# A change to a kernel

A Trainium2 kernel in raw Bass. Each change is traced through the code before it is run; then its result is given, and at the end why.

## The inputs

The reference program's inputs, by name, type and shape:

~~~text
L0_attn_x: float32 [8, 512, 256]
L0_attn_ln_gamma: float32 [256]
L0_attn_ln_beta: float32 [256]
L0_attn_W_in: float32 [1024, 256]
L0_attn_conv_w: float32 [512, 1, 4]
L0_attn_conv_b: float32 [512]
L0_attn_W_out: float32 [256, 512]
L0_attn_A: float32 [16, 16]
L0_attn_Bm: float32 [16, 512]
L0_attn_Cm: float32 [16, 512]
L0_ffn_w1: float32 [8, 256, 1024]
L0_ffn_b1: float32 [8, 1024]
L0_ffn_w2: float32 [8, 1024, 256]
L0_ffn_b2: float32 [8, 256]
L0_ffn_wr: float32 [256, 8]
L0_ffn_br: float32 [8]
L0_c: float32 [8, 256]
L0_wmod: float32 [256, 1536]
~~~

## The kernel

This version passes the check below. Parts that the changes do not touch are left out, as marked.

~~~python
from contextlib import ExitStack
import concourse.bass as bass
from concourse import mybir
F32 = mybir.dt.float32
F32R = mybir.dt.float32r
BF16 = mybir.dt.bfloat16
I32 = mybir.dt.int32
ALU = mybir.AluOpType
ACT = mybir.ActivationFunctionType
AX = mybir.AxisListType
P = 128
EPS = 1e-5
class Step:
    TURN = 1
    def __init__(self, turns, plus):
        self.turns, self.plus = turns, plus
        self.place = plus % self.TURN
        self.turn = turns + plus // self.TURN if plus >= self.TURN else turns
        self.n = turns * self.TURN + plus
    def __add__(self, k):
        return type(self)(self.turns, self.plus + k)
class Batch(Step):
    TURN = 2
class Tile(Step):
    TURN = 4
def bcast(ap, axis, n):
    ap = ap.unsqueeze(axis)
    shape = list(ap.shape)
    shape[axis] = n
    return ap.to_broadcast(shape)
def adaln_mamba_moe(nc, x, gamma, beta, W_in, W_inT, conv_w, conv_b, W_outT, A, AT, BmT, Cm,
                    w1, b1, w2, b2, wr, br, cT, wmod, out):
    B, L, D = x.shape
    T = B * L
    DI = W_outT.shape[0]
    NS = A.shape[0]
    E, _, FF = w1.shape
    KD = D // P
    KC = DI // P
    KF = FF // P
    JT = L // P
    NT = T // P
    CH = P // NS
    NC = L // CH
    LEVELS = NC.bit_length() - 1
    TAPS = conv_w.shape[2]
    SLOTS = (T - E) // P + E
    NM = wmod.shape[1] // D
    GB = (NM - 1) * D
    WE = KD * FF
    FAR = 2 * T
    table = nc.dram_tensor("token_rows", [T, 3 * D], F32).ap()
    mod_dram = nc.dram_tensor("mod_rows", [B, NM * D], F32).ap()
    gb_dram = nc.dram_tensor("gb_rows", [B, D], F32).ap()
    bias_dram = nc.dram_tensor("bias_parts", [3, E * (FF + D)], BF16).ap()
    ctx = ExitStack()
    with ctx:
        def sb(name, shape, dt=F32):
            return ctx.enter_context(nc.sbuf_tensor(name, shape, dt))
        def sem(name):
            return ctx.enter_context(nc.semaphore(name))
        raw = sb("raw", [P, 2, WE + KF * D])
        stage = sb("stage", [P, WE + KF * D])
        w_parts = sb("w_parts", [P, 2, 2, WE + KF * D], F32R)
# ... lines 65 to 112 left out
        cm_t = raw[:, 1, 0:DI]
        w_ga = raw[:, 1, DI + 2 * L:DI + 2 * L + KC * D].rearrange("p (k n) -> p k n", k=KC)
        v_sb = raw[0:NS, 1, DI:DI + L]
        spread = raw[:, 1, DI + L:DI + 2 * L]
        wmod_sb = raw[:, 0, 0:KD * NM * D].rearrange("p (k n) -> p k n", k=KD)
        wx_nat = raw[:, 0, KD * NM * D:4096].rearrange("p (k d) -> p k d", k=KC)
        mod_sb = xh[0:B, :, :, :].rearrange("p a j d -> p (a j d)")[:, 0:NM * D]
        sgn = y_sb[0:B, 0, :]
        silc = y_sb[:, 1, 0:2 * KD * B].rearrange("p (s k b) -> p s k b", s=2, k=KD)
        bmT = y_sb[:, 3, 0:KC * NS].rearrange("p (k s) -> p k s", k=KC)
        NB = E * (FF + D) // P
# ... lines 124 to 132 left out
        r_cmp = h2T.rearrange("p k t -> p (k t)")[:, 256:576]
        after_hot = mods[:, 3 * NT * SLOTS:]
        small = after_hot[:, 0:10 * NT].rearrange("p (v t) -> p v t", v=10)
        r_m1, r_mv, r_m2, r_dif, r_gate, r_slot, r_lo, r_hi = (small[:, i, :] for i in range(8))
        r_int = small[:, 8, :].bitcast(I32)
        r_int2 = small[:, 9, :].bitcast(I32)
        r_cnt2 = sb("r_cnt2", [P, 2])
        r_e = sb("r_e", [P, 6, E + 1])
        hot_lo = [y_sb[:, :, :].rearrange("p k t -> p (k t)").rearrange("p (t m) -> p t m", m=P),
                  xh[:, :, :, :].rearrange("p a j d -> p (a j d)").rearrange("p (t m) -> p t m", m=P)]
        hot_hi = mods[:, 0:NT * SLOTS].rearrange("p (t k) -> p t k", t=NT)
        hot_val = mods[:, NT * SLOTS:3 * NT * SLOTS].rearrange("p (t v k) -> p t v k", t=NT, v=2)
        inv = after_hot[:, 320:398].rearrange("p (v k) -> p v k", v=2)
        idx_f = after_hot[:, 398:476].rearrange("p (v k) -> p v k", v=2)
        idx_i = after_hot[:, 476:554].bitcast(I32).rearrange("p (v k) -> p v k", v=2)
        tile_tab = sb("tile_tab", [1, 4, SLOTS], I32)
        EXPERT, PLACE, OTHER, PART = range(4)
        ek_f = sb("ek_f", [1, 2, SLOTS])
        idx_k = sb("idx_k", [P, Tile.TURN, 2], I32)
        bias = proj[0:3, :].bitcast(BF16)
        bias1 = bias[:, 0:E * FF].rearrange("p (e n) -> p e n", e=E)
        bias2 = bias[:, E * FF:E * (FF + D)].rearrange("p (e n) -> p e n", e=E)
        rows = mods[:, 0:Tile.TURN * 3 * D].rearrange("p (b n) -> p b n", b=Tile.TURN)
        hid = xh[:, :, :, :].rearrange("p a j d -> p a (j d)")
        res = rec[:, 0:2, :].rearrange("p a (b d) -> p (a b) d", b=2)
        banks = [ctx.enter_context(nc.psum_tensor(f"bank{i}", [P, 512], F32)) for i in range(8)]
        ROT, ROTN = 2, 4
        OUT0 = 6
        TR = (0, 7)
        rot = [banks[ROT + i][:, :] for i in range(ROTN)]
        state_ps = banks[1]
        ld_w, ld_small, ld_wmod = sem("ld_w"), sem("ld_small"), sem("ld_wmod")
        ld_x = [sem(f"ld_x{i}") for i in range(2)]
        ld_mp = [sem(f"ld_mp{i}") for i in range(2)]
        ld_cm = sem("ld_cm")
        ld_stage, ld_raw, w_hi, w_lo = sem("ld_stage"), sem("ld_raw"), sem("w_hi"), sem("w_lo")
        st_mod, st_bias, st_rec = sem("st_mod"), sem("st_bias"), sem("st_rec")
        ld_bias = sem("ld_bias")
# ... lines 171 to 186 left out
        ro_d, ro_p, ro_a = sem("ro_d"), sem("ro_p"), sem("ro_a")
        idx_done = sem("idx_done")
        got = [sem(f"got{i}") for i in range(Tile.TURN)]
        put = [sem(f"put{i}") for i in range(Tile.TURN)]
        t1_ps, hT_hi, hT_lo = sem("t1_ps"), sem("hT_hi"), sem("hT_lo")
        f1_ps, hid_done = sem("f1_ps"), sem("hid_done")
        t2_ps, hidT_hi, hidT_lo, f2_ps = sem("t2_ps"), sem("hidT_hi"), sem("hidT_lo"), sem("f2_ps")
        gated, res_done = sem("gated"), sem("res_done")
        def batches(eng, step):
            step(Batch(0, 0), first=True, last=False)
            with eng.Fori(0, B // 2 - 1) as r:
                step(Batch(r, 1), first=False, last=False)
                step(Batch(r, 2), first=False, last=False)
            step(Batch(B // 2 - 1, 1), first=False, last=True)
        def tiles(eng, step):
            turns = (SLOTS - 1) // Tile.TURN
            with eng.Fori(0, turns) as r:
                for p in range(1, Tile.TURN + 1):
                    step(Tile(r, 0) + p)
            for k in range(turns * Tile.TURN + 1, SLOTS):
                step(Tile(0, 0) + k)
        def is_last(k):
            return isinstance(k.n, int) and k.n == SLOTS - 1
        FIRST_TILE, LAST_TILE = Tile(0, 0), Tile(0, 0) + (SLOTS - 1)
        def hold(eng, s, value):
            eng.wait_ge(s, value)
            eng.sem_inc(held, 1)
        def load_expert(eng, dst, e, done):
            eng.dma_start(dst[:, 0:WE].rearrange("p (k n) -> p k n", k=KD),
                          w1[e].rearrange("(k p) n -> p k n", p=P)).then_inc(done, 16)
            eng.dma_start(dst[:, WE:].rearrange("p (k n) -> p k n", k=KF),
                          w2[e].rearrange("(k p) n -> p k n", p=P)).then_inc(done, 16)
        def at(ap, i):
            return ap[:, bass.ds(i, 1)].rearrange("p o n -> p (o n)")
        def lookup(eng, what, k):
            return eng.value_load(tile_tab[0:1, what, bass.ds(k.n, 1)], min_val=0, max_val=(E - 1 if what == EXPERT else 1))
        AHEAD = 1
        def start_ahead(eng, *sems):
            for s in sems:
                eng.sem_inc(s, AHEAD)
        MOD_READY = 15
        BIAS_READY = 20
        POWERS_READY = 35
        N_CONST = 24
        NORM = 10
        NORM_H = NORM + 2
        HOT_READY, DIFF_READY, CNTB_READY, LO_READY, INDEX_READY = 5, 8, 11, 33, 47
        SCAN = LEVELS + 4
        block = ctx.enter_context(nc.Block())
        @block.sync
        def _(sp):
            x_v = x.rearrange("b (j p) d -> b p j d", p=P)
            start_ahead(sp, st_rec)
            def load_in(b):
                sp.dma_start(x_sb[:, b.place], x_v[b.n]).then_inc(ld_x[b.place], 16)
            def load_mod_in(b):
                sp.dma_start(mod_in[:, b.place].rearrange("p v d -> p (v d)"),
                             mod_dram[b.n, 0:3 * D].partition_broadcast(P)).then_inc(ld_x[b.place], 16)
            def load_mod_post(b):
                sp.dma_start(mod_post[:, b.place].rearrange("p v d -> p (v d)"),
                             mod_dram[b.n, 3 * D:GB].partition_broadcast(P)).then_inc(ld_mp[b.place], 16)
            def store_rows(b):
                sp.wait_ge(h2_done, 2 * JT * b.n + 2 * JT)
                sp.dma_start(table.rearrange("(b j p) n -> b p j n", p=P, j=JT)[b.n, :, :, 0:2 * D],
                             rec[:, :, :]).then_inc(st_rec, 16)
# ... lines 252 to 277 left out
            for b in (Batch(0, 0), Batch(0, 1)):
                load_mod_in(b)
                load_mod_post(b)
            sp.wait_ge(w_lo, 2)
            load_expert(sp, stage[:, :], 1, ld_stage)
            for b in range(B):
# ... lines 284 to 287 left out
            def step(i, first, last):
                if first:
                    return
                if not last:
                    sp.wait_ge(xh_done, 2 * i.n)
                    sp.wait_ge(w_ga_done, i.n)
                    load_in(i + 1)
                    load_mod_in(i + 1)
                store_rows(i + -1)
                if not last:
                    load_mod_post(i + 1)
# ... lines 299 to 305 left out
            for e in range(3, E):
                sp.wait_ge(ld_raw, 32 * (e - 2))
                if e >= 4:
                    sp.wait_ge(w_lo, 2 * (e - 1))
                load_expert(sp, raw[:, e % 2], e, ld_raw)
        @block.scalar
        def _(act):
# ... lines 313 to 316 left out
            def first_hi(e):
                act.wait_ge(ld_stage, 32 * (e + 1))
                for h in range(2):
                    act.activation(w_parts[:, e, 0, h * WE:(h + 1) * WE], stage[:, h * WE:(h + 1) * WE],
                                   ACT.Copy).then_inc(w_hi, 1)
            first_hi(0)
            act.wait_ge(ld_small, 16 * 12)
            def trans_out(b):
                for k in range(KD):
                    act.wait_ge(xn_trans, KD * b.n + k + 1)
                    act.activation(xnT[:, k, :], banks[TR[k]][:, :], ACT.Identity, bias=gb_col[:, 1, k:k + 1],
                                   scale=gb_col[:, 0, k:k + 1]).then_inc(xnT_done, 1)
            def v_out(b):
                act.wait_ge(v_ps, b.n + 1)
                act.activation(v_sb, banks[TR[1]][0:NS, :], ACT.Copy).then_inc(v_done, 1)
            def h2_out(b):
                for k in range(KD):
                    act.wait_ge(h2_trans, AHEAD + KD * b.n + k + 1)
                    act.activation(h2T[:, k, :], banks[TR[k]][:, :], ACT.Copy).then_inc(h2T_done, 1)
            def normalize(b, first):
                if not first:
                    act.wait_ge(xn_trans, KD * b.n)
                act.wait_ge(norm_h, NORM_H * (b.n + 1))
                for j in range(JT):
                    act.activation(xn_sb[:, j, :], h_sb[:, j, :], ACT.Identity, bias=shift_h[:, 1, j:j + 1],
                                   scale=mr[:, 1, 1, j:j + 1]).then_inc(xn_done, 1)
# ... lines 343 to 345 left out
            def step(i, first, last):
# ... lines 347 to 351 left out
                for j in range(KC):
                    if j == 2 and not last:
                        normalize(i + 1, False)
                    act.wait_ge(xz_ps, 2 * KC * i.n + KC + j + 1)
                    act.activation(conv[:, j, :], rot[j], ACT.Identity, bias=cb[:, j:j + 1],
# ... lines 357 to 370 left out
            h2_out(Batch(B // 2 - 1, 1))
            act.wait_ge(ro_d, DIFF_READY)
            act.activation(r_gate, r_dif, ACT.Sigmoid).then_inc(ro_a, 1)
            def gelu(k):
                for h in range(2):
                    if not k is FIRST_TILE:
                        act.wait_ge(t2_ps, AHEAD + 2 * (k + -1).n)
                    act.wait_ge(f1_ps, 2 * k.n + h + 1)
                    act.activation(hid[:, k.place % 2, 512 * h:512 * h + 512], banks[1 + 2 * (k.place % 2) + h][:, :],
                                   ACT.Gelu).then_inc(hid_done, 1)
            def hT_out(k):
                act.wait_ge(t1_ps, k.n + 1)
                act.activation(hT[:, k.place % 2, 0, :], banks[0][:, 0:D], ACT.Copy).then_inc(hT_hi, 1)
            def hidT_out(k):
                for h in range(2):
                    act.wait_ge(t2_ps, AHEAD + 2 * k.n + h + 1)
                    act.activation(hidT[:, 0, 512 * h:512 * h + 512], banks[5 + h][:, :], ACT.Copy).then_inc(hidT_hi, 1)
            def part(k):
                with act.If(lookup(act, PART, k) > 0):
                    e, other = lookup(act, EXPERT, k), lookup(act, OTHER, k)
                    act.wait_ge(f2_ps, k.n)
                    act.wait_ge(ld_raw, 32 * e)
                    for h in range(2):
                        act.activation(at(w_parts[:, :, 0, h * WE:(h + 1) * WE], other),
                                       at(raw[:, :, h * WE:(h + 1) * WE], other), ACT.Copy).then_inc(w_hi, 1)
            hT_out(FIRST_TILE)
            hT_out(FIRST_TILE + 1)
            gelu(FIRST_TILE)
            def tile(k):
                hidT_out(k + -1)
                if not is_last(k):
                    hT_out(k + 1)
                gelu(k)
                part(k)
            tiles(act, tile)
            hidT_out(LAST_TILE)
        @block.gpsimd
        def _(pool):
            made = [0]
            def const(ins):
                made[0] += 1
                ins.then_inc(cst, 1)
                pool.wait_ge(cst, made[0])
            const(pool.memset(powers[:, 0, (CH + 1) * NS:], 0.0))
            const(pool.memset(own_row[:, :], 1.0))
            const(pool.affine_select(out=own_row[:, :], in_=own_row[:, :], compare_op=ALU.is_ge, fill=0.0,
                                     base=-NS * (CH - 1), pattern=[[NS, CH]], channel_multiplier=1))
            const(pool.affine_select(out=own_row[:, :], in_=own_row[:, :], compare_op=ALU.is_ge, fill=0.0,
                                     base=NS * CH - 1, pattern=[[-NS, CH]], channel_multiplier=-1))
# ... lines 420 to 434 left out
            for dst, pattern, base, mult in ((iota, [[1, P]], 0, 0), (tok1, [[P, NT]], 1, 1),
                                             (rev, [[-1, E]], E, 0), (k128, [[P, NT]], 0, 0)):
                const(pool.iota(dst[:, :], pattern=pattern, base=base, channel_multiplier=mult,
                                allow_small_or_imprecise_dtypes=True))
            const(pool.memset(r_e[:, 0, E:E + 1], float(T)))
            assert made[0] == N_CONST
# ... lines 441 to 444 left out
                def op(o, a, b_, f):
                    steps[0] += 1
                    pool.tensor_tensor(o, a, b_, f).then_inc(sem, 1)
                def so_far():
                    pool.wait_ge(sem, total * b.n + steps[0])
# ... lines 450 to 471 left out
            def norms_in(b):
                norm(b, stat[:, 0], mr[:, 0], stats_x, norm_x)
                norm(b, stat[:, 1], mr[:, 1], stats_h, norm_h, NORM_H)
            def residual(b, first):
                pool.wait_ge(ld_x[b.place], 32 * (b.turn + 1))
                pool.wait_ge(h_done, 2 * JT * b.n + 2 * JT)
                if not first:
                    pool.wait_ge(x1_done, 2 * (b + -1).n)
                pool.tensor_tensor(xh[:, b.place], h_sb, bcast(mod_in[:, b.place, 2, :], 1, JT),
                                   ALU.mult).then_inc(xh_done, 1)
                pool.wait_ge(xh_done, 2 * b.n + 1)
                pool.tensor_tensor(xh[:, b.place], xh[:, b.place], x_sb[:, b.place],
                                   ALU.add).then_inc(xh_done, 1)
            def first_lo(e):
                for h in range(2):
                    pool.wait_ge(w_hi, 2 * e + h + 1)
                    pool.tensor_tensor(w_parts[:, e, 1, h * WE:(h + 1) * WE], stage[:, h * WE:(h + 1) * WE],
                                       w_parts[:, e, 0, h * WE:(h + 1) * WE].bitcast(F32),
                                       ALU.subtract).then_inc(w_lo, 1)
            first_lo(0)
            norms_in(Batch(0, 0))
            pool.wait_ge(ld_w, 32)
            residual(Batch(0, 0), True)
            def step(i, first, last):
                if not last:
# ... lines 497 to 502 left out
                                   ALU.mult).then_inc(w_ga_done, 1)
                if not last:
                    residual(i + 1, first)
                for j in range(KC):
                    pool.wait_ge(zg_done, KC * i.n + j + 1)
                    pool.wait_ge(t_done, KC * i.n + j + 1)
                    pool.tensor_tensor(y_sb[:, j, :], conv[:, j, :], zg[:, j, :],
                                       ALU.mult).then_inc(y_done, 1)
                if first:
                    first_lo(1)
            batches(pool, step)
            norm(Batch(B // 2 - 1, 1), stat_c, mr[:, 2], stats_p, norm_p)
            pool.wait_ge(st_rec, AHEAD + 16 * B)
            pool.wait_ge(st_mod, 16 * (2 + B))
            pool.wait_ge(ro_d, INDEX_READY)
            def gather(k):
                pool.tensor_copy(idx_k[:, k.place, :],
                                 idx_i[:, :, bass.ds(k.n, 1)].rearrange("p v o -> p (v o)")).then_inc(idx_done, 1)
                hold(pool, idx_done, k.n + 1)
                pool.indirect_dma_start(
                    out=rows[:, k.place, :], out_offset=None, in_=table,
                    in_offset=bass.IndirectOffsetOnAxis(ap=idx_k[:, k.place, 0:1], axis=0)).then_inc(got[k.place], 16)
            def scatter(k):
                hold(pool, res_done, AHEAD + k.n + 1)
                pool.indirect_dma_start(
                    out=out.rearrange("b l d -> (b l) d"),
                    out_offset=bass.IndirectOffsetOnAxis(ap=idx_k[:, k.place, 1:2], axis=0),
                    in_=res[:, k.place, :], in_offset=None,
                    bounds_check=T - 1, oob_is_err=False).then_inc(put[k.place], 16)
            def turn(k):
                scatter(k)
                hold(pool, put[k.place], 16 * (k.turn + 1))
                gather(k + Tile.TURN)
            for k in range(Tile.TURN):
                gather(Tile(0, k))
            whole = (SLOTS - Tile.TURN) // Tile.TURN
            with pool.Fori(0, whole) as r:
                for p in range(Tile.TURN):
                    turn(Tile(r, p))
            for k in range(whole * Tile.TURN, SLOTS - Tile.TURN):
                turn(Tile(0, 0) + k)
            for k in range(SLOTS - Tile.TURN, SLOTS):
                scatter(Tile(0, 0) + k)
            for p in range(Tile.TURN):
                pool.wait_ge(put[p], 16 * ((SLOTS - p + Tile.TURN - 1) // Tile.TURN))
        @block.vector
        def _(dve):
            chained = [0]
            def link(ins, s=su_d):
                chained[0] += 1
                ins.then_inc(s, 1)
                dve.wait_ge(s, chained[0])
            start_ahead(dve, lg_done, res_done, gated)
            dve.wait_ge(su_a, 1)
            link(dve.tensor_tensor(silc[:, 0], silc[:, 0], silc[:, 1], ALU.mult))
            dve.wait_ge(su_p, 1)
            row = [banks[v // 2][0:B, (v % 2) * D:(v % 2) * D + D] for v in range(NM)]
            dst = [mod_sb[:, v * D:(v + 1) * D] for v in range(NM)]
            for v in (0, 3):
                link(dve.tensor_copy(dst[v], row[v]))
            for v in (1, 4):
                link(dve.tensor_scalar(dst[v], row[v], 1.0, None, ALU.add))
            for v in (2, 5):
                link(dve.tensor_scalar(sgn[:, 0:D], row[v], 0.0, 2.0, ALU.is_ge, ALU.mult))
                link(dve.tensor_copy(dst[v], row[v]))
                link(dve.scalar_tensor_tensor(sgn[:, D:2 * D], dst[v], -1.0, dst[v], ALU.mult, ALU.max))
                link(dve.tensor_scalar(sgn[:, D:2 * D], sgn[:, D:2 * D], 0.25, None, ALU.max))
                link(dve.scalar_tensor_tensor(dst[v], sgn[:, 0:D], -1.0, sgn[:, D:2 * D], ALU.add, ALU.mult))
            assert chained[0] == MOD_READY
            dve.wait_ge(ld_small, 16 * 12)
            link(dve.tensor_copy(bias_3[:, 0], bias_raw))
            link(dve.tensor_tensor(bias_rest[:, 0], bias_raw, bias_3[:, 0], ALU.subtract))
            link(dve.tensor_copy(bias_3[:, 1], bias_rest[:, 0]))
            link(dve.tensor_tensor(bias_rest[:, 1], bias_rest[:, 0], bias_3[:, 1], ALU.subtract))
            link(dve.tensor_copy(bias_3[:, 2], bias_rest[:, 1]))
            assert chained[0] == BIAS_READY
# ... lines 579 to 591 left out
            def stats_in(b):
                dve.wait_ge(ld_x[b.place], 32 * (b.turn + 1))
                for j in range(JT):
                    dve.bn_stats(stat[:, 0, j, :], x_sb[:, b.place, j, :]).then_inc(stats_x, 1)
            def modulate_scale(b):
                dve.wait_ge(xh_done, 2 * b.n)
                dve.wait_ge(xn_done, JT * b.n)
                dve.wait_ge(norm_x, NORM * (b.n + 1))
                for j in range(JT):
                    dve.scalar_tensor_tensor(h_sb[:, j, :], x_sb[:, b.place, j, :], mr[:, 0, 0, j:j + 1],
                                             mod_in[:, b.place, 1, :], ALU.subtract, ALU.mult).then_inc(h_done, 1)
            def modulate_shift(b):
                for j in range(JT):
                    dve.wait_ge(h_done, 2 * JT * b.n + j + 1)
                    dve.scalar_tensor_tensor(h_sb[:, j, :], h_sb[:, j, :], mr[:, 0, 1, j:j + 1],
                                             mod_in[:, b.place, 0, :], ALU.mult, ALU.add).then_inc(h_done, 1)
            def stats_h_in(b):
                for j in range(JT):
                    dve.wait_ge(h_done, 2 * JT * b.n + JT + j + 1)
                    dve.bn_stats(stat[:, 1, j, :], h_sb[:, j, :]).then_inc(stats_h, 1)
            def taps(i, j):
                dve.wait_ge(tap0_done, KC * i.n + j + 1)
                for d in range(1, TAPS):
                    if d > 1:
                        dve.wait_ge(conv_done, 3 * KC * i.n + 3 * j + d - 1)
                    dve.scalar_tensor_tensor(conv[:, j, d:], rot[j][:, 0:L - d],
                                             cw[:, j, TAPS - 1 - d:TAPS - d], conv[:, j, d:],
                                             ALU.mult, ALU.add).then_inc(conv_done, 1)
            def chunk_states(i):
                dve.wait_ge(so_ps, KC * i.n)
                dve.wait_ge(loc_ps, i.n + 1)
                dve.tensor_copy(l_state[:, :], state_ps[:, 0:NC]).then_inc(scan_done, 1)
                dve.tensor_copy(e_state[:, :], state_ps[0:NS, 0:NC]).then_inc(scan_done, 1)
            def double(i, lv):
                m = 1 << lv
                dve.wait_ge(scan_ps, (LEVELS + 1) * i.n + lv + 1)
                dve.tensor_tensor(e_state[:, m:], e_state[:, m:], state_ps[0:NS, NC:2 * NC - m],
                                  ALU.add).then_inc(scan_done, 1)
            def all_states(i):
                dve.wait_ge(scan_ps, (LEVELS + 1) * (i.n + 1))
                dve.tensor_tensor(l_state[:, 1:], l_state[:, 1:], state_ps[:, 2 * NC:3 * NC - 1],
                                  ALU.add).then_inc(scan_done, 1)
                dve.wait_ge(scan_done, SCAN * i.n + LEVELS + 3)
                dve.tensor_tensor(spread.rearrange("p (c t) -> p c t", t=CH), bcast(l_state[:, :], 2, CH),
                                  bcast(own_row[:, :], 1, NC), ALU.mult).then_inc(scan_done, 1)
            def add_states(i, j):
                dve.wait_ge(silu_done, KC * i.n + j + 1)
                dve.wait_ge(so_ps, KC * i.n + j + 1)
                dve.tensor_tensor(conv[:, j, :], conv[:, j, :], rot[j], ALU.add).then_inc(t_done, 1)
            def residual_out(b):
                dve.wait_ge(st_rec, AHEAD + 16 * b.n)
                dve.wait_ge(h2_trans, AHEAD + KD * b.n)
                dve.wait_ge(xh_done, 2 * b.n + 2)
                for h in range(2):
                    dve.wait_ge(op_ps, 2 * b.n + h + 1)
                    dve.tensor_tensor(rec[:, 2 * h:2 * h + 2, D:], banks[OUT0 + h][:, :].rearrange("p (j d) -> p j d", j=2),
                                      xh[:, b.place, 2 * h:2 * h + 2, :], ALU.add).then_inc(x1_done, 1)
                for h in range(2):
                    dve.wait_ge(x1_done, 2 * b.n + h + 1)
                    for j in (2 * h, 2 * h + 1):
                        dve.bn_stats(stat_c[:, j, :], rec[:, j, D:]).then_inc(stats_p, 1)
            def modulate_out(b):
                dve.wait_ge(ld_mp[b.place], 16 * (b.turn + 1))
                dve.wait_ge(norm_p, NORM * (b.n + 1))
                for j in range(JT):
                    dve.scalar_tensor_tensor(rec[:, j, 0:D], rec[:, j, D:], mr[:, 2, 0, j:j + 1],
                                             mod_post[:, b.place, 1, :], ALU.subtract, ALU.mult).then_inc(h2_done, 1)
                for j in range(JT):
                    dve.wait_ge(h2_done, 2 * JT * b.n + j + 1)
                    dve.scalar_tensor_tensor(rec[:, j, 0:D], rec[:, j, 0:D], mr[:, 2, 1, j:j + 1],
                                             mod_post[:, b.place, 0, :], ALU.mult, ALU.add).then_inc(h2_done, 1)
            def keep_logits(b):
                dve.wait_ge(lg_ps, b.n + 1)
                dve.tensor_tensor(logits[:, bass.ds(b.n * JT, JT), :],
                                  banks[OUT0][:, 0:JT * E].rearrange("p (j e) -> p j e", j=JT),
                                  bcast(br_sb[:, :], 1, JT), ALU.add).then_inc(lg_done, 1)
# ... lines 668 to 706 left out
            def route(ins):
                link(ins, ro_d)
            lg = logits[:, :, :]
            dve.wait_ge(lg_done, AHEAD + B)
            route(dve.tensor_reduce(r_m1, lg, AX.X, ALU.max))
            route(dve.tensor_tensor(r_val, lg, bcast(r_m1, 2, E), ALU.is_equal))
# ... lines 713 to 732 left out
            route(dve.tensor_reduce(ntile, cmp, AX.X, ALU.add))
            route(dve.tensor_scalar(ntile, ntile, 1.0, None, ALU.max))
            cmp = r_cmp[:, 0:E * E].rearrange("p (e f) -> p e f", e=E)
            route(dve.tensor_tensor(cmp, lt_e[:, :, :], bcast(ntile, 1, E), ALU.mult))
            route(dve.tensor_reduce(first_t, cmp, AX.X, ALU.add))
            route(dve.tensor_tensor(end_t, first_t, ntile, ALU.add))
            route(dve.scalar_tensor_tensor(off, first_t, float(P), start, ALU.mult, ALU.subtract))
            dve.wait_ge(ro_p, 3)
            route(dve.tensor_tensor(r_sum, banks[4][:, 0:2 * P].rearrange("p (e t) -> p e t", e=E),
# ... lines 742 to 744 left out
            route(dve.tensor_copy(r_int, r_slot))
            route(dve.tensor_scalar(r_int2, r_int, P - 1, None, ALU.bitwise_and))
            route(dve.tensor_copy(r_lo, r_int2))
            route(dve.tensor_scalar(r_int2, r_int, P.bit_length() - 1, None, ALU.arith_shift_right))
            route(dve.tensor_copy(r_hi, r_int2))
            route(dve.tensor_tensor(hot_hi, bcast(iota[:, 0:SLOTS], 1, NT), bcast(r_hi, 2, SLOTS), ALU.is_equal))
            route(dve.tensor_tensor(hot_val[:, :, 0, :], hot_hi, bcast(tok1[:, :], 2, SLOTS), ALU.mult))
            dve.wait_ge(ro_a, 1)
            route(dve.tensor_tensor(hot_val[:, :, 1, :], hot_hi, bcast(r_gate, 2, SLOTS), ALU.mult))
            half = NT // 2
            for c in range(2):
                route(dve.tensor_tensor(hot_lo[c], bcast(iota[:, :], 1, half),
                                        bcast(r_lo[:, c * half:(c + 1) * half], 2, P), ALU.is_equal))
            assert chained[0] == LO_READY
            cmp = r_cmp[0:1, 0:SLOTS * E].rearrange("p (k e) -> p k e", k=SLOTS)
            route(dve.tensor_tensor(cmp, bcast(iota[0:1, 0:SLOTS], 2, E), bcast(end_t[0:1, :], 1, SLOTS), ALU.is_ge))
            route(dve.tensor_reduce(ek_f[:, 1, :], cmp, AX.X, ALU.add))
            route(dve.tensor_scalar(ek_f[:, 0, :], ek_f[:, 1, :], float(E - 1), None, ALU.min))
            route(dve.tensor_copy(tile_tab[:, EXPERT, :], ek_f[:, 0, :]))
            route(dve.tensor_scalar(tile_tab[:, PLACE, :], tile_tab[:, EXPERT, :], 1, None, ALU.bitwise_and))
            route(dve.tensor_scalar(tile_tab[:, OTHER, :], tile_tab[:, PLACE, :], 0, None, ALU.is_equal))
            route(dve.tensor_tensor(ek_f[:, 1, 1:], ek_f[:, 0, 1:], ek_f[:, 0, 0:SLOTS - 1], ALU.subtract))
            route(dve.tensor_scalar(ek_f[:, 0, :], ek_f[:, 0, :], float(E - 1), None, ALU.is_lt))
            route(dve.tensor_tensor(tile_tab[:, PART, 1:], ek_f[:, 1, 1:], ek_f[:, 0, 1:], ALU.mult))
            dve.wait_ge(ro_p, 4)
            route(dve.tensor_copy(inv[:, :, :], banks[5][:, 0:2 * SLOTS].rearrange("p (v k) -> p v k", v=2)))
            route(dve.tensor_scalar(idx_f[:, 0, :], inv[:, 0, :], -1.0, 0.0, ALU.add, ALU.max))
            route(dve.tensor_copy(idx_i[:, 0, :], idx_f[:, 0, :]))
            route(dve.tensor_scalar(idx_f[:, 1, :], inv[:, 0, :], 0.0, float(FAR), ALU.is_equal, ALU.mult))
            route(dve.scalar_tensor_tensor(idx_i[:, 1, :], idx_f[:, 1, :], -1.0, inv[:, 0, :], ALU.add, ALU.add))
            assert chained[0] == INDEX_READY
            def hT_low(k):
                dve.wait_ge(hT_hi, k.n + 1)
                dve.tensor_tensor(hT[:, k.place % 2, 1, :], banks[0][:, 0:D], hT[:, k.place % 2, 0, :].bitcast(F32),
                                  ALU.subtract).then_inc(hT_lo, 1)
            def hidT_low(k):
                for h in range(2):
                    dve.wait_ge(hidT_hi, 2 * k.n + h + 1)
                    dve.tensor_tensor(hidT[:, 1, 512 * h:512 * h + 512], banks[5 + h][:, :],
                                      hidT[:, 0, 512 * h:512 * h + 512].bitcast(F32), ALU.subtract).then_inc(hidT_lo, 1)
            def part(k):
                with dve.If(lookup(dve, PART, k) > 0):
                    e, other = lookup(dve, EXPERT, k), lookup(dve, OTHER, k)
                    for h in range(2):
                        dve.wait_ge(w_hi, 2 * e + 3 + h)
                        dve.tensor_tensor(at(w_parts[:, :, 1, h * WE:(h + 1) * WE], other),
                                          at(raw[:, :, h * WE:(h + 1) * WE], other),
                                          at(w_parts[:, :, 0, h * WE:(h + 1) * WE].bitcast(F32), other),
                                          ALU.subtract).then_inc(w_lo, 1)
            def finish(k):
                dve.wait_ge(f2_ps, k.n + 1)
                dve.scalar_tensor_tensor(res[:, k.place, :], banks[7][:, 0:D], inv[:, 1, bass.ds(k.n, 1)],
                                         rows[:, k.place, 2 * D:], ALU.mult, ALU.mult).then_inc(gated, 1)
                dve.wait_ge(gated, AHEAD + k.n + 1)
                dve.tensor_tensor(res[:, k.place, :], res[:, k.place, :], rows[:, k.place, D:2 * D],
                                  ALU.add).then_inc(res_done, 1)
            hT_low(FIRST_TILE)
            hT_low(FIRST_TILE + 1)
            def tile(k):
                hidT_low(k + -1)
                if not is_last(k):
                    hT_low(k + 1)
                finish(k + -1)
                part(k)
            tiles(dve, tile)
            hidT_low(LAST_TILE)
            finish(LAST_TILE)
        @block.tensor
        def _(pe):
            start_ahead(pe, h2_trans, t2_ps)
            pe.wait_ge(su_d, 1)
            for v in range(NM // 2):
                for k in range(KD):
                    mm = pe.matmul(banks[v][0:B, :], silc[:, 0, k, :], wmod_sb[:, k, v * 512:(v + 1) * 512],
                                   start=(k == 0), stop=(k == KD - 1))
            mm.then_inc(su_p, 1)
            pe.wait_ge(ld_small, 16 * 12)
            for c in range(KD):
                for k in range(KC):
                    mm = pe.matmul(banks[3][:, c * NS:(c + 1) * NS], wx_nat[:, k, c * P:(c + 1) * P], bmT[:, k, :],
                                   start=(k == 0), stop=(k == KC - 1))
            mm.then_inc(su_p, 1)
            at_pow = [powers[:, 0, j * NS:(j + 1) * NS] for j in range(CH + 1)]
            a_pow = [powers[:, 1, j * NS:(j + 1) * NS] for j in range(CH)]
            for k in range(2, CH + 1):
                pe.wait_ge(su_d, BIAS_READY + k)
                pe.matmul(banks[4][0:NS, 0:NS], a_pow[CH - 1], at_pow[CH - k + 1], start=True, stop=True)
                pe.matmul(banks[4][0:NS, NS:2 * NS], at_pow[CH - 1], a_pow[CH - k + 1],
                          start=True, stop=True).then_inc(su_p, 1)
            for lv in range(1, LEVELS):
                pe.wait_ge(su_d, BIAS_READY + CH + 1 + lv)
                pe.matmul(banks[4][0:NS, 0:NS], dbl[:, lv - 1, 1], dbl[:, lv - 1, 0], start=True, stop=True)
                pe.matmul(banks[4][0:NS, NS:2 * NS], dbl[:, lv - 1, 0], dbl[:, lv - 1, 1],
                          start=True, stop=True).then_inc(su_p, 1)
            pe.wait_ge(su_d, POWERS_READY)
            pe.wait_ge(ld_w, 32)
            pe.wait_ge(ld_cm, 16 * CH)
            pe.wait_ge(cst, N_CONST)
            def xn_transpose(b, first):
                for k in range(KD):
                    if k == 1 and not first:
                        pe.wait_ge(x1_done, 2 * (b + -1).n)
                    for j in range(JT):
                        if k == 0:
                            pe.wait_ge(xn_done, JT * b.n + j + 1)
                        tr = pe.transpose(banks[TR[k]][:, j * P:(j + 1) * P], xn_sb[:, j, k * P:(k + 1) * P], ident[:, :])
                    tr.then_inc(xn_trans, 1)
            def state_inputs(b):
                pe.wait_ge(xnT_done, KD * (b.n + 1))
                for k in range(KD):
                    mm = pe.matmul(banks[TR[1]][0:NS, :], g_in[:, k, :], xnT[:, k, :], start=(k == 0), stop=(k == KD - 1))
                mm.then_inc(v_ps, 1)
            def local_states(b):
                pe.wait_ge(v_done, b.n + 1)
                for s in range(CH):
                    mm = pe.matmul(state_ps[:, 0:NC], powers[:, 0, (s + 1) * NS:(s + 1) * NS + P], v_sb[:, s::CH],
                                   start=(s == 0), stop=(s == CH - 1))
                mm.then_inc(loc_ps, 1)
            def project(b, j, is_x):
                c = j * P + (0 if is_x else DI)
                for k in range(KD):
                    mm = pe.matmul(rot[j], w_in[:, k, c:c + P], xnT[:, k, :], start=(k == 0), stop=(k == KD - 1))
                mm.then_inc(xz_ps, 1)
            def double(i, lv):
                m = 1 << lv
                hold(pe, scan_done, SCAN * i.n + 2 + lv)
                pe.matmul(state_ps[0:NS, NC:2 * NC - m], dbl[:, lv, 0], e_state[:, 0:NC - m],
                          start=True, stop=True).then_inc(scan_ps, 1)
            def carry_states(i):
                pe.wait_ge(scan_done, SCAN * i.n + 2 + LEVELS)
                pe.matmul(state_ps[:, 2 * NC:3 * NC - 1], powers[:, 0, 0:CH * NS], e_state[:, 0:NC - 1],
                          start=True, stop=True).then_inc(scan_ps, 1)
            def state_out(i, j):
                if j == 0:
                    pe.wait_ge(scan_done, SCAN * (i.n + 1))
                pe.wait_ge(conv_done, 3 * KC * i.n + 3 * j + 3)
                pe.matmul(rot[j], cm_t[:, j * P:(j + 1) * P], spread, start=True, stop=True).then_inc(so_ps, 1)
            def project_out(b, j):
                if j == 0:
                    pe.wait_ge(y_done, KC * (b.n + 1))
                    pe.wait_ge(w_ga_done, b.n + 1)
                    pe.wait_ge(lg_done, AHEAD + b.n)
                for k in range(KC):
                    mm = pe.matmul(banks[OUT0 + j // 2][:, (j % 2) * D:(j % 2 + 1) * D],
                                   y_sb[:, k, j * P:(j + 1) * P], w_ga[:, k, :], start=(k == 0), stop=(k == KC - 1))
                if j % 2 == 1:
                    mm.then_inc(op_ps, 1)
            def h2_transpose(b, v_left):
                pe.wait_ge(h2_done, 2 * JT * (b.n + 1))
                for k in range(KD):
                    if k == 1:
                        pe.wait_ge(v_done, v_left)
                    for j in range(JT):
                        tr = pe.transpose(banks[TR[k]][:, j * P:(j + 1) * P], rec[:, j, k * P:(k + 1) * P], ident[:, :])
                    tr.then_inc(h2_trans, 1)
            def router(b):
                pe.wait_ge(h2T_done, KD * (b.n + 1))
                for j in range(JT):
                    for k in range(KD):
                        mm = pe.matmul(banks[OUT0][:, j * E:(j + 1) * E], h2T[:, k, j * P:(j + 1) * P], wr_sb[:, k, :],
                                       start=(k == 0), stop=(k == KD - 1))
                mm.then_inc(lg_ps, 1)
# ... lines 907 to 910 left out
                def project_x(j):
                    pe.wait_ge(zg_done, KC * i.n + j + 1)
                    project(i, j, True)
# ... lines 914 to 949 left out
            router(Batch(B // 2 - 1, 1))
            pe.wait_ge(ro_d, HOT_READY)
            for c in range(2):
                mm = pe.matmul(banks[2][:, c:c + 1], onehot[:, c * P:(c + 1) * P], ones_bf[:, 0:1], start=True, stop=True)
            mm.then_inc(ro_p, 1)
            pe.wait_ge(ro_d, CNTB_READY)
            for c in range(2):
                mm = pe.matmul(banks[3][:, 0:2 * P], r_cntb[:, c, :], lt_et[:, c, :], start=(c == 0), stop=(c == 1))
            mm.then_inc(ro_p, 1)
            pe.matmul(banks[4][:, 0:2 * P], lt_tok[:, :], onehot, start=True, stop=False)
            for c in range(2):
                mm = pe.matmul(banks[4][:, 0:2 * P], r_cntb[:, c, :], lt_et[:, c, :], start=False, stop=(c == 1))
            mm.then_inc(ro_p, 1)
            for t in range(NT):
                if t % (NT // 2) == 0:
                    pe.wait_ge(ro_d, LO_READY - 1 + t // (NT // 2))
                mm = pe.matmul(banks[5][:, 0:2 * SLOTS], hot_lo[t // (NT // 2)][:, t % (NT // 2), :],
                               hot_val[:, t, :, :].rearrange("p v k -> p (v k)"), start=(t == 0), stop=(t == NT - 1))
            mm.then_inc(ro_p, 1)
            pe.wait_ge(ld_bias, 16)
            pe.wait_ge(ro_d, INDEX_READY)
            def matmul_parts(bank, xT, w, start):
                pe.matmul(bank, xT[0], w[0], start=start, stop=False)
                pe.matmul(bank, xT[0], w[1], start=False, stop=False)
                pe.matmul(bank, xT[1], w[0], start=False, stop=False)
            def turn_in(k):
                if k is not FIRST_TILE:
                    pe.wait_ge(hT_lo, k.n)
                pe.wait_ge(got[k.place], 16 * (k.turn + 1))
                for c in range(KD):
                    tr = pe.transpose(banks[0][:, c * P:(c + 1) * P], rows[:, k.place, c * P:(c + 1) * P], ident[:, :])
                tr.then_inc(t1_ps, 1)
            def up(k):
                e, place = lookup(pe, EXPERT, k), lookup(pe, PLACE, k)
                if k is not FIRST_TILE:
                    pe.wait_ge(hid_done, AHEAD + 2 * (k + -1).n)
                hold(pe, w_lo, 2 * e + 2)
                pe.wait_ge(hT_lo, k.n + 1)
                bw = bias1[:, bass.ds(e, 1), :].rearrange("p o n -> p (o n)")
                for h in range(2):
                    bank = banks[1 + 2 * (k.place % 2) + h][:, :]
                    for c in range(KD):
                        cut = slice(c * FF + 512 * h, c * FF + 512 * h + 512)
                        matmul_parts(bank, [hT[:, k.place % 2, v, c * P:(c + 1) * P] for v in range(2)],
                                     [at(w_parts[:, :, v, cut], place) for v in range(2)], c == 0)
                    pe.matmul(bank, ones_bf[0:3, :], bw[:, 512 * h:512 * h + 512],
                              start=False, stop=True).then_inc(f1_ps, 1)
            def turn_hidden(k):
                hold(pe, hid_done, AHEAD + 2 * (k.n + 1))
                for i in range(KF):
                    tr = pe.transpose(banks[5 + i // 4][:, (i % 4) * P:(i % 4 + 1) * P],
                                      hid[:, k.place % 2, i * P:(i + 1) * P], ident[:, :])
                    if i % 4 == 3:
                        tr.then_inc(t2_ps, 1)
            def down(k):
                e, place = lookup(pe, EXPERT, k), lookup(pe, PLACE, k)
                hold(pe, gated, AHEAD + k.n)
                pe.wait_ge(hidT_lo, 2 * k.n + 2)
                bw = bias2[:, bass.ds(e, 1), :].rearrange("p o n -> p (o n)")
                for i in range(KF):
                    matmul_parts(banks[7][:, 0:D], [hidT[:, v, i * P:(i + 1) * P] for v in range(2)],
                                 [at(w_parts[:, :, v, WE + i * D:WE + (i + 1) * D], place) for v in range(2)], i == 0)
                pe.matmul(banks[7][:, 0:D], ones_bf[0:3, :], bw, start=False, stop=True).then_inc(f2_ps, 1)
            turn_in(FIRST_TILE)
            turn_in(FIRST_TILE + 1)
            up(FIRST_TILE)
            def tile(k):
                turn_hidden(k + -1)
                if not is_last(k):
                    turn_in(k + 1)
                up(k)
                down(k + -1)
            tiles(pe, tile)
            turn_hidden(LAST_TILE)
            down(LAST_TILE)
_INS = ['x', 'ln_gamma', 'ln_beta', 'W_in', 'W_inT', 'conv_w', 'conv_b', 'W_outT', 'A', 'AT', 'BmT', 'Cm',
        'w1', 'b1', 'w2', 'b2', 'wr', 'br', 'cT', 'wmod']
_OUTS = [((8, 512, 256), 'float32')]
def kernel(**inputs):
# ... lines 1029 to 1036 left out
    for name in ('ln_gamma', 'ln_beta', 'conv_b', 'conv_w'):
        a = given[name]
        given[name] = a.reshape((a.shape[0] // P, P) + a.shape[2:]).swapaxes(0, 1)
    nc = _bacc.Bacc("TRN2", target_bir_lowering=False, num_devices=1)
    arrays, args = {}, []
    for name in _INS:
        a = _np.ascontiguousarray(given[name])
        arrays[f"in_{name}_dram"] = a
        args.append(nc.dram_tensor(f"in_{name}_dram", a.shape, _mybir.dt.from_np(a.dtype), kind="ExternalInput").ap())
    for i, (shape, dtype) in enumerate(_OUTS):
        dt = _mybir.dt.from_np(_np.dtype(dtype))
        args.append(nc.dram_tensor(f"out_{i}_dram", shape, dt, kind="ExternalOutput").ap())
# ... lines 1049 to 1052 left out
~~~

## The check

Each version is built for the chip and then run in the instruction-level simulator with its race detector on. The run must end, and the outputs must be finite and agree with the reference within bounds. A version can fail by a data race, a semaphore race, a deadlock, NaN or inf, wrong values, a read of memory that it has not written, or a refusal by the build. The simulator fills memory that was never written with NaN and refuses most reads of bytes that still belong to an earlier tile. The race detector takes semaphore waits and drains, with what follows from them, as order. Queue order serves between TensorE's matmuls and transposes, except in the row-tile case below; on another engine it does not order a compute instruction's write after an earlier compute instruction's read, whatever the distance. It also counts as data races, when nothing orders them, two engines on one PSUM bank and 32-partition quadrant, reads included; two matmuls from different row tiles of one tiling mode into one bank and quadrant; and two Pool instructions in which different Q7 cores both read or both write the same 16 partitions, the cores being counted from each operand's start partition. A wait on an engine's compute instruction covers its earlier compute instructions. Most reads of SBUF or PSUM bytes last written under another tensor's name are refused, padding included.

## Change 1, to the kernel above

~~~diff
--- before.py
+++ after.py
@@ -148,7 +148,7 @@
         tile_tab = sb("tile_tab", [1, 4, SLOTS], I32)
         EXPERT, PLACE, OTHER, PART = range(4)
         ek_f = sb("ek_f", [1, 2, SLOTS])
-        idx_k = sb("idx_k", [P, Tile.TURN, 2], I32)
+        idx_k = sb("idx_k", [P, 2, Tile.TURN], I32)
         bias = proj[0:3, :].bitcast(BF16)
         bias1 = bias[:, 0:E * FF].rearrange("p (e n) -> p e n", e=E)
         bias2 = bias[:, E * FF:E * (FF + D)].rearrange("p (e n) -> p e n", e=E)
@@ -230,7 +230,7 @@
         N_CONST = 24
         NORM = 10
         NORM_H = NORM + 2
-        HOT_READY, DIFF_READY, CNTB_READY, LO_READY, INDEX_READY = 5, 8, 11, 33, 47
+        HOT_READY, DIFF_READY, CNTB_READY, LO_READY, INDEX_READY = 5, 8, 11, 33, 48
         SCAN = LEVELS + 4
         block = ctx.enter_context(nc.Block())
         @block.sync
@@ -385,14 +385,16 @@
                 for h in range(2):
                     act.wait_ge(t2_ps, AHEAD + 2 * k.n + h + 1)
                     act.activation(hidT[:, 0, 512 * h:512 * h + 512], banks[5 + h][:, :], ACT.Copy).then_inc(hidT_hi, 1)
-            def part(k):
+            def part(k, h):
                 with act.If(lookup(act, PART, k) > 0):
                     e, other = lookup(act, EXPERT, k), lookup(act, OTHER, k)
-                    act.wait_ge(f2_ps, k.n)
+                    if h == 0:
+                        act.wait_ge(f1_ps, 2 * k.n)
+                    else:
+                        act.wait_ge(f2_ps, k.n)
                     act.wait_ge(ld_raw, 32 * e)
-                    for h in range(2):
-                        act.activation(at(w_parts[:, :, 0, h * WE:(h + 1) * WE], other),
-                                       at(raw[:, :, h * WE:(h + 1) * WE], other), ACT.Copy).then_inc(w_hi, 1)
+                    act.activation(at(w_parts[:, :, 0, h * WE:(h + 1) * WE], other),
+                                   at(raw[:, :, h * WE:(h + 1) * WE], other), ACT.Copy).then_inc(w_hi, 1)
             hT_out(FIRST_TILE)
             hT_out(FIRST_TILE + 1)
             gelu(FIRST_TILE)
@@ -400,8 +402,9 @@
                 hidT_out(k + -1)
                 if not is_last(k):
                     hT_out(k + 1)
+                part(k + -1, 1)
+                part(k, 0)
                 gelu(k)
-                part(k)
             tiles(act, tile)
             hidT_out(LAST_TILE)
         @block.gpsimd
@@ -515,34 +518,49 @@
             pool.wait_ge(st_rec, AHEAD + 16 * B)
             pool.wait_ge(st_mod, 16 * (2 + B))
             pool.wait_ge(ro_d, INDEX_READY)
+            GATHER, SCATTER = 0, 1
+            def pick(what, k):
+                pool.tensor_copy(idx_k[:, what, k.place:k.place + 1], idx_i[:, what, bass.ds(k.n, 1)]).then_inc(idx_done, 1)
             def gather(k):
-                pool.tensor_copy(idx_k[:, k.place, :],
-                                 idx_i[:, :, bass.ds(k.n, 1)].rearrange("p v o -> p (v o)")).then_inc(idx_done, 1)
-                hold(pool, idx_done, k.n + 1)
                 pool.indirect_dma_start(
                     out=rows[:, k.place, :], out_offset=None, in_=table,
-                    in_offset=bass.IndirectOffsetOnAxis(ap=idx_k[:, k.place, 0:1], axis=0)).then_inc(got[k.place], 16)
+                    in_offset=bass.IndirectOffsetOnAxis(ap=idx_k[:, GATHER, k.place:k.place + 1], axis=0)
+                ).then_inc(got[k.place], 16)
             def scatter(k):
-                hold(pool, res_done, AHEAD + k.n + 1)
                 pool.indirect_dma_start(
                     out=out.rearrange("b l d -> (b l) d"),
-                    out_offset=bass.IndirectOffsetOnAxis(ap=idx_k[:, k.place, 1:2], axis=0),
+                    out_offset=bass.IndirectOffsetOnAxis(ap=idx_k[:, SCATTER, k.place:k.place + 1], axis=0),
                     in_=res[:, k.place, :], in_offset=None,
                     bounds_check=T - 1, oob_is_err=False).then_inc(put[k.place], 16)
-            def turn(k):
+            def turn(k, first=False):
+                if not first:
+                    before = k + -1
+                    hold(pool, put[before.place], 16 * (before.turn + 1))
+                pick(GATHER, k + Tile.TURN)
+                pick(SCATTER, k)
+                hold(pool, res_done, AHEAD + k.n + 1)
+                hold(pool, idx_done, 2 * k.n + Tile.TURN + 2)
+                gather(k + Tile.TURN)
                 scatter(k)
-                hold(pool, put[k.place], 16 * (k.turn + 1))
-                gather(k + Tile.TURN)
+            def leave(k):
+                pick(SCATTER, k)
+                pool.wait_ge(res_done, AHEAD + k.n + 1)
+                pool.wait_ge(idx_done, k.n + 1 + SLOTS)
+                scatter(k)
             for k in range(Tile.TURN):
+                pick(GATHER, Tile(0, k))
+            for k in range(Tile.TURN):
+                pool.wait_ge(idx_done, k + 1)
                 gather(Tile(0, k))
-            whole = (SLOTS - Tile.TURN) // Tile.TURN
+            turn(FIRST_TILE, first=True)
+            whole = (SLOTS - Tile.TURN - 1) // Tile.TURN
             with pool.Fori(0, whole) as r:
-                for p in range(Tile.TURN):
+                for p in range(1, Tile.TURN + 1):
                     turn(Tile(r, p))
-            for k in range(whole * Tile.TURN, SLOTS - Tile.TURN):
+            for k in range(whole * Tile.TURN + 1, SLOTS - Tile.TURN):
                 turn(Tile(0, 0) + k)
             for k in range(SLOTS - Tile.TURN, SLOTS):
-                scatter(Tile(0, 0) + k)
+                leave(Tile(0, 0) + k)
             for p in range(Tile.TURN):
                 pool.wait_ge(put[p], 16 * ((SLOTS - p + Tile.TURN - 1) // Tile.TURN))
         @block.vector
@@ -765,6 +783,7 @@
             route(dve.tensor_scalar(tile_tab[:, OTHER, :], tile_tab[:, PLACE, :], 0, None, ALU.is_equal))
             route(dve.tensor_tensor(ek_f[:, 1, 1:], ek_f[:, 0, 1:], ek_f[:, 0, 0:SLOTS - 1], ALU.subtract))
             route(dve.tensor_scalar(ek_f[:, 0, :], ek_f[:, 0, :], float(E - 1), None, ALU.is_lt))
+            route(dve.tensor_scalar(tile_tab[:, PART, 0:1], tile_tab[:, EXPERT, 0:1], 0, None, ALU.mult))
             route(dve.tensor_tensor(tile_tab[:, PART, 1:], ek_f[:, 1, 1:], ek_f[:, 0, 1:], ALU.mult))
             dve.wait_ge(ro_p, 4)
             route(dve.tensor_copy(inv[:, :, :], banks[5][:, 0:2 * SLOTS].rearrange("p (v k) -> p v k", v=2)))
@@ -782,15 +801,14 @@
                     dve.wait_ge(hidT_hi, 2 * k.n + h + 1)
                     dve.tensor_tensor(hidT[:, 1, 512 * h:512 * h + 512], banks[5 + h][:, :],
                                       hidT[:, 0, 512 * h:512 * h + 512].bitcast(F32), ALU.subtract).then_inc(hidT_lo, 1)
-            def part(k):
+            def part(k, h):
                 with dve.If(lookup(dve, PART, k) > 0):
                     e, other = lookup(dve, EXPERT, k), lookup(dve, OTHER, k)
-                    for h in range(2):
-                        dve.wait_ge(w_hi, 2 * e + 3 + h)
-                        dve.tensor_tensor(at(w_parts[:, :, 1, h * WE:(h + 1) * WE], other),
-                                          at(raw[:, :, h * WE:(h + 1) * WE], other),
-                                          at(w_parts[:, :, 0, h * WE:(h + 1) * WE].bitcast(F32), other),
-                                          ALU.subtract).then_inc(w_lo, 1)
+                    dve.wait_ge(w_hi, 2 * e + 3 + h)
+                    dve.tensor_tensor(at(w_parts[:, :, 1, h * WE:(h + 1) * WE], other),
+                                      at(raw[:, :, h * WE:(h + 1) * WE], other),
+                                      at(w_parts[:, :, 0, h * WE:(h + 1) * WE].bitcast(F32), other),
+                                      ALU.subtract).then_inc(w_lo, 1)
             def finish(k):
                 dve.wait_ge(f2_ps, k.n + 1)
                 dve.scalar_tensor_tensor(res[:, k.place, :], banks[7][:, 0:D], inv[:, 1, bass.ds(k.n, 1)],
@@ -804,10 +822,13 @@
                 hidT_low(k + -1)
                 if not is_last(k):
                     hT_low(k + 1)
+                part(k + -1, 1)
+                part(k, 0)
                 finish(k + -1)
-                part(k)
             tiles(dve, tile)
             hidT_low(LAST_TILE)
+            before = LAST_TILE + -Tile.TURN
+            dve.wait_ge(put[before.place], 16 * (before.turn + 1))
             finish(LAST_TILE)
         @block.tensor
         def _(pe):
@@ -983,7 +1004,7 @@
                 e, place = lookup(pe, EXPERT, k), lookup(pe, PLACE, k)
                 if k is not FIRST_TILE:
                     pe.wait_ge(hid_done, AHEAD + 2 * (k + -1).n)
-                hold(pe, w_lo, 2 * e + 2)
+                hold(pe, w_lo, 2 * e + 1)
                 pe.wait_ge(hT_lo, k.n + 1)
                 bw = bias1[:, bass.ds(e, 1), :].rearrange("p o n -> p (o n)")
                 for h in range(2):
@@ -1004,6 +1025,7 @@
             def down(k):
                 e, place = lookup(pe, EXPERT, k), lookup(pe, PLACE, k)
                 hold(pe, gated, AHEAD + k.n)
+                hold(pe, w_lo, 2 * e + 2)
                 pe.wait_ge(hidT_lo, 2 * k.n + 2)
                 bw = bias2[:, bass.ds(e, 1), :].rearrange("p o n -> p (o n)")
                 for i in range(KF):
~~~

### Trace

1. Hunks in order.
- `idx_k` becomes `[P, 2, Tile.TURN]` I32, the same 32 bytes.
- `INDEX_READY` goes from 47 to 48 (`ro_d`).
- ACT `part(k, h)` splits into halves: h=0 waits on `f1_ps >= 2k`, h=1 on `f2_ps >= k`. It writes `w_parts[:, other, 0]`, reads `raw`, and increments `w_hi`.
- ACT `tile` now runs `part(k-1,1)`, `part(k,0)`, then `gelu(k)`.
- Pool gets `pick`, a new `turn` and `leave`. They touch `idx_k`, `rows`, `res`, `got`, `put`, `idx_done`, `res_done`.
- DVE gets one added `route`, which writes `tile_tab[:, PART, 0:1]`.
- DVE `part(k, h)` splits the same way (`w_hi`, `w_lo`).
- DVE `tile` is reordered, and a `put` wait is added before `finish(LAST_TILE)`.
- PE `up` waits on `w_lo >= 2e+1`.
- PE `down` gains `w_lo >= 2e+2`.

2. Sizes. T = 4096, NT = 32. `inv` spans 78 = 2*SLOTS, so SLOTS = 39, and (4096-E)//128 + E = 39 gives E = 8. `tiles` has turns = 9, so the loop covers k = 1..36 and the tail covers 37 and 38. Pool `whole` = (39-4-1)//4 = 8. That gives turn(0), a loop over 1..32, tail turns 33 and 34, and leaves 35..38.

3. Is `PART[0]` written before `part(0,1)` reads it? The new route writes `EXPERT[0]*0` as I32 and raises the chain by one to 48, matching the constant. It lies after the `LO_READY` assert, so 33 stands. ACT reaches the lookup after `hT_out(0)`, which waits on `t1_ps`, and PE issues that after `ro_d >= 48`. DVE's own `link` wait covers its lookup.

4. Do the `idx_done` counts hold? The four initial picks give 1..4, and gather k waits for k+1. turn(k) adds two picks, for a total of 4+2(k+1) = 2k+6, which equals `2*k.n + TURN + 2`. turn(0) needs 6 and turn(34) needs 74. leave(35) adds one to make 75 = 35+1+39, and leave(38) reaches 78 = 77+1. One engine increments the semaphore and every count matches.

5. Does `pick(GATHER, k+4)` overwrite an index that gather(k) still reads? The slot is `idx_k[:, 0, k.place]`, and the pick comes before the `res_done` hold of turn(k).
- Turn k ≥ 1 first holds `put` of scatter(k-1), which followed `res_done >= AHEAD+k`, that is finish(k-1).
- finish(k-1) waits on `f2_ps >= k`, which is down(k-1).
- PE issues down(k-1) after `turn_in(k)`, which waited on `got[k.place] >= 16*(turn+1)`. So gather(k) is complete for k ≥ 1.
- turn(0) has `first=True` and no `put` hold. Pool runs `wait_ge(idx_done, 4)`, issues gather(3), and then `pick(GATHER, Tile 4)` writes `idx_k[:, 0, 0:1]`.
- gather(0) reads that same word as its `in_offset`. Between the two there is no wait on `got[0]`, `res_done` or `put`. The only waits are `idx_done` 1..4, which precede or sit among the gathers and count only picks.
- In the passing code, the copy for gather(4) came after `hold(pool, res_done, AHEAD+1)` and `hold(put[0], 16)`. This change drops both waits for that write.
- The Trainium skill's DMA page states that the completion semaphore is the ordering a kernel has for a DMA. The check does not order a compute instruction's write after an earlier DMA's read by queue order on Pool.
- The write of tile 4's index is therefore unordered against gather(0)'s index read. This pair exists on every schedule.

6. `pick(SCATTER, k)` against scatter(k-4), which uses the same word. In turn(k) the hold on `put` of k-1 and the earlier holds cover k-4. The leaves hold nothing on `put`, so they rely on the turns:
- turn(34) holds scatter(33), so 31, 32 and 33 are covered for leave(35), (36) and (37).
- leave(38) writes place 2 (38 % 4), which scatter(34) reads, and no Pool wait names `put[2] >= 144` before the pick.
- Through leave(37)'s wait `res_done >= 39`, finish(37) is covered. The added DVE wait on `put[2]` comes after finish(37), just before finish(38).
- `pick` precedes the `res_done >= 40` wait in leave(38), so that order is not inherited. This is a second unordered write against an index read, late in the run.

7. Does finish(k) overwrite `res[:, place]` under scatter(k-4)? finish(k) follows down(k), which PE issues after turn_in(k+1) and, inside tile(k+1), turn_in(k+2).
- gather(k+2) is issued in turn(k-2), after the `put` hold of scatter(k-3), with scatter(k-4) held one turn earlier. This closes every k up to 36.
- k=37: turn_in(38) follows turn(34), which holds scatter(33).
- k=38: the added wait uses before = 34, place 2, turn 8, value 144, which is scatter(34), the ninth on `put[2]`.
- `rows` is overwritten by gather(k+4) only after `res_done >= AHEAD+k+1`, which covers finish(k) and turn_in(k).

8. Weight halves. The first tile k of expert e has PART set and loads expert e+1 into `other`, where e-1 sat.
- Half 0 is read by up(k-1), whose increments bring `f1_ps` to 2k. The wait matches.
- Half 1 is read last by down(k-1), which brings `f2_ps` to k. `part(k,1)` waits for k.
- The order of `w_hi` increments is (e,0), (e,1), (e+1,0), because `part(k-1,1)` precedes `part(k,0)`. For e=1 the values are 5 and 6, equal to `2e+3+h`.
- `w_lo` reaches 2e+3 after half 0, which up for e+1 needs as 2(e+1)+1. It reaches 2e+4 after half 1, which down needs.
- `part(38,1)` is never issued. This matters only if tile 38 starts an expert below 7, and `ntile >= 1` within 39 slots excludes that.

9. Is there a cycle? Take one-tile experts, with k starting e and k+1 starting e+1.
- up(k+1) needs DVE `part(k,0)` in tile(k), which needs ACT `part(k,0)`.
- That needs up(k-1), hT_out(k+1) and, for `part(k-1,1)`, down(k-2). All precede up(k) on PE.
- DVE tile(k) parts wait on those ACT copies and on `ld_raw`. SP's load of e+1 waits on `w_lo >= 2e`. That value comes from half 1 of the part of expert e-1, issued at the latest as `part(k-1,1)`, ahead of `part(k,0)`.
- down(k-1) needs `gated` from finish(k-2) in tile(k-1), and `w_lo` from a part no later than tile(k-1).
- On Pool, gather(k+4) in turn(k) needs finish(k). finish(k) needs turn_in(k+2), from turn(k-2). No cycle appears.

10. Operand legality. `pick` is a Pool copy of I32 in SBUF, both operands from partition 0. The two picks write different words, core by core. The final `put` totals stay at 160, 160, 160 and 144. Parts of `kernel`, `norm` and `step` are left out and decide nothing here.

11. Ranking. The counts agree, the weight waits close, and no deadlock is found. The first fault is step 5: `pick(GATHER, Tile 4)` in turn(0) writes `idx_k[:, 0, 0:1]` with nothing ordering it after gather(0)'s read. It is met at the start of the expert phase on every schedule. The leave(38) overlap of step 6 comes later and is of the same kind. The forecast is a data race.

Verdict before the run: it fails with a data race (chance of passing: 10 in 100).

### Result

The version failed with a data race.

~~~text
RaceCondition: Single-core race (core 0)
WRITE(idx_k) without proper synchronization with prior op READ(idx_k) that updates got0 to 16, but this WRITE only waited on got0 >= 0.
Prior Instruction I-1874 :  PL DMACopy out=[dt.float32@mods_set:[[4608, 128], [1, 768]]] in=[dt.float32@token_rows_set:[[768, 4096], [1, 768]], dt.int32@idx_k_set:[[8, 128], [1, 1]], R[Pool_last_index_1872]] queue=qPoolDynamic mode=Copy oob_is_err=True cce_op=AluOpType.bypass single_packet=False ant_dge_precooked=False  update:S[got0]+=16
Current Instruction I-1887 :  PL TensorCopy out=[dt.int32@idx_k_set:[[8, 128], [1, 1]]] in=[dt.int32@mods_set+4224:[[4608, 128], [1, 1]]]  update:S[idx_done]++1
~~~

## Trying a fix

Step 5 found it: I-1887 is `pick(GATHER, k + Tile.TURN)` in turn(0), writing the `idx_k` word that gather(0), I-1874, reads, with `got0` waited to 0 instead of 16. A repair must wait for `got[0]` there. Step 6's `leave(38)` needs its pick after the `res_done` wait.

~~~diff
--- before.py
+++ after.py
@@ -534,5 +534,7 @@
                     bounds_check=T - 1, oob_is_err=False).then_inc(put[k.place], 16)
             def turn(k, first=False):
-                if not first:
+                if first:
+                    hold(pool, got[k.place], 16 * (k.turn + 1))
+                else:
                     before = k + -1
                     hold(pool, put[before.place], 16 * (before.turn + 1))
@@ -544,6 +546,6 @@
                 scatter(k)
             def leave(k):
+                pool.wait_ge(res_done, AHEAD + k.n + 1)
                 pick(SCATTER, k)
-                pool.wait_ge(res_done, AHEAD + k.n + 1)
                 pool.wait_ge(idx_done, k.n + 1 + SLOTS)
                 scatter(k)
~~~

The hold on `got[0]` at 16 puts gather(0)'s index read before the first pick of turn(0). Later turns inherit `got[k.place]` through PE and `res_done`. In leave(38), `res_done` at 40 follows the vector engine's wait for `put[2]` at 144, hence scatter(34). No count changes, and neither wait needs later Pool work, so no cycle arises. The remaining risk is a second fault in the split weight halves that the early stop hid. Chance of passing: 85 in 100.

The patched version passed the check.

The pass confirms that the patched version meets the check; it was not run on a chip. The `got[0]` hold cures the reported fault and keeps turn(0)'s picks ahead of its `res_done` hold. A repair need not name `got[0]`: picks placed after that `res_done` hold would be covered through `turn_in(0)`. A wait for `put[2]` at 144 before the pick would likewise serve `leave(38)`. The `leave` hunk follows the code, but no run tested it alone. It gives up picking before the `res_done` wait in all four leaves, more than leaves 35 to 37 need, since turns 32 to 34 already hold their scatters.

## Why change 1 failed

The rule is the check's: on Pool, queue order does not put a compute instruction's write after an earlier DMA's read, so a new index needs the completion of the DMA that reads the old one, directly or through a chain. In the original kernel that chain was the `res_done` hold and the `put` hold of the same turn, both before the copy.

The second overlap falls under the same rule, and no run reported it.

When gather(0) reads its index on a chip is not settled here. A late read would fetch tile 4's rows for tile 0.

The trace in hindsight. Step 5 decided it, naming the exact pair and the two waits that had protected it. Step 6's second race is real by the code, and the patched version moves the pick behind a wait that covers it.

Step 9 is false in "half 1 of the part of expert e-1, issued at the latest as `part(k-1,1)`". By step 8's count that instruction brings `w_lo` to 2e+2. The value 2e comes from half 1 at the first tile of expert e-2, at the latest `part(k-2,1)`. The DVE parts name no `ld_raw` wait either; they inherit it from the ACT copies. The no-cycle finding still holds.

No deciding step rested on left-out lines. The patched version keeps the split weight waits, and its pass supports the findings of steps 7 to 9 in the simulator only.

To carry over. When a write, such as an index copy for an indirect DMA, moves ahead of a wait, check that each earlier DMA that reads those bytes is covered by its completion semaphore, directly or through a chain. Test the peeled first turn and the closing `leave` calls separately, since they skip the loop's `put` hold.
